# A change to a kernel

A Trainium2 kernel in raw Bass. Each change is traced through the code before it is run; then its result is given, and at the end why.

## The inputs

The reference program's inputs, by name, type and shape:

~~~text
x: float32 [4, 32, 32, 768]
L0_conv_Wqkv: float32 [768, 2304]
L0_conv_Wproj: float32 [768, 768]
L0_conv_bproj: float32 [768]
L0_conv_rel_pos_h: float32 [63, 64]
L0_conv_rel_pos_w: float32 [63, 64]
L1_conv_qkv_w: float32 [768, 2304]
L1_conv_qkv_b: float32 [2304]
L1_conv_proj_w: float32 [768, 768]
L1_conv_proj_b: float32 [768]
L1_conv_rel_pos_h: float32 [95, 64]
L1_conv_rel_pos_w: float32 [95, 64]
~~~

## The kernel

This version passes the check below. Parts that the changes do not touch are left out, as marked.

~~~python
from contextlib import ExitStack
import concourse.bass as bass
from concourse import mybir
F32 = mybir.dt.float32
F32R = mybir.dt.float32r
ALU = mybir.AluOpType
ACT = mybir.ActivationFunctionType
AX_X = mybir.AxisListType.X
P = 128
LAYERS, B, HW, C = 2, 4, 32, 768
S = HW * HW
HEADS, HD = 12, 64
PAIRS = HEADS // 2
CT = C // P
GROUPS = 32
HALF = 512
WC = 256
QKV_CHUNKS, PROJ_CHUNKS = 3 * C // WC, C // WC
CHUNKS = QKV_CHUNKS + PROJ_CHUNKS
SCALE = HD ** -0.5
EPS = 1e-5
STEPS = 8
AHEAD = 2
PROBS = 4
BA, BB, BH, BW = 4, 2, 8, 16
CHANNELS = slice(0, P, 2)
REL_W, REL_H = slice(1, P, 4), slice(3, P, 8)
MAX_ROW = 7
MAX_REL = [slice(1, P, 4), slice(3, P, 4)]
SET = 4
VH, VL = STEPS * (HD + 1), STEPS * HD
VHEAD = VH + VL
REL_BANKS = (0, 1, 2, 3, 6, 7)
ROWS = HW // 2
RECIPS = 2 * 16 * PAIRS
K_PLACE = (2, 2, 0, 1, 3, 2)
V_PLACE = (0, 1, 2, 3, 0, 3)
FIRST_MAX = {(3, 4): (0, 0), (3, 5): (0, 1), (4, 0): (0, 2), (5, 0): (0, 3), (4, 1): (0, 4), (5, 1): (0, 5), (4, 2): (0, 6),
             (5, 2): (0, 7), (5, 3): (1, 0), (4, 4): (1, 1), (4, 5): (1, 2), (5, 4): (1, 3)}
V_ORDER = [(d, k) for d in range(4) for k in range(CT)] + [(d, k) for k in range(4) for d in (4, 5)] + [
    (d, k) for d in (4, 5) for k in (4, 5)]
STAGED = [("q", m) for m in range(CT)] + [("k", 0), ("r", 0), ("r", 1), ("k", 1), ("r", 2), ("k", 2), ("r", 3), ("k", 3),
# ... lines 43 to 50 stand in the diff
            return ctx.enter_context(nc.sbuf_tensor(name, shape, dt))
        def sem(name):
            return ctx.enter_context(nc.semaphore(name))
        sums_dram = nc.dram_tensor("sums_scratch", (LAYERS * B, HEADS, S), F32, kind="Internal").ap()
        recips_dram = nc.dram_tensor("recips_scratch", (LAYERS * B, HEADS, S), F32, kind="Internal").ap()
        split_dram = {what: nc.dram_tensor(what + "_scratch", (PAIRS, P, 2, S), F32, kind="Internal").ap() for what in "qkr"}
        PART = {"q": (1, 0), "k": (0, 1), "r": (0, 1)}
        col_dram = nc.dram_tensor("col_scratch", (LAYERS, P, HW, P), F32, kind="Internal").ap()
        max_code_dram = nc.dram_tensor("max_code_scratch", (HD, S), F32, kind="Internal").ap()
        score_code_dram = nc.dram_tensor("score_code_scratch", (HD, S), F32, kind="Internal").ap()
        state = nc.dram_tensor("state_scratch", ((LAYERS + 1) * B, C, S), F32, kind="Internal").ap()
        R = sb("R", [P, 27 * S], F32R)
        def rtile(i, count=1):
            return R[:, i * S:(i + count) * S]
# ... lines 65 to 74 left out
        def wsplit(slot, low):
            o = (12 if slot else 15) * S + low * CT * WC
            return R[:, o:o + CT * WC].rearrange("p (k n) -> p k n", k=CT)
        col_table = rtile(18, 4).bitcast(F32).rearrange("p (a n) -> p a n", n=P)
        stage = [[rtile(23 + 2 * i + low) for low in range(2)] for i in range(2)]
        recip = sb("recip", [P, S])
        odd_out = sb("odd_out", [HD + 1, S])
        p32 = sb("p32", [P, 2, S])
        row_table = p32[:, :, :].rearrange("p u s -> p (u s)").rearrange("p (a n) -> p a n", n=2 * HW)
        with nc.sbuf_tensor("images", [P, HEADS * VHEAD], F32) as images:
            pass
        V = sb("V", [P, HEADS * VHEAD], F32R)
        v_heads = V[:, :].rearrange("p (h r) -> p h r", h=HEADS)
        xT = images[:, 0:CT * S].rearrange("p (m s) -> p m s", m=CT)
        qT = xT
        resid = images[:, 6 * VHEAD:6 * VHEAD + CT * S].rearrange("p (m s) -> p m s", m=CT)
        qTw = resid
        def v_high(h):
            return V[:, h * VHEAD:h * VHEAD + VH].rearrange("p (t c) -> p t c", c=HD + 1)
        def v_low(h):
            return V[:, h * VHEAD + VH:(h + 1) * VHEAD].rearrange("p (t c) -> p t c", c=HD)
        attn = sb("attn", [P, CT, S])
# ... lines 97 to 104 stand in the diff
        memb = sb("memb", [P, CT, GROUPS])
        membt = sb("membt", [GROUPS, CT, P])
        stats = sb("stats", [P, CT, 12])
        mv = sb("mv", [P, CT, 2])
        gstat = sb("gstat", [GROUPS, 4])
        cmean = sb("cmean", [P, CT])
        crstd = sb("crstd", [P, CT])
        dev = sb("dev", [P, CT])
        dev2 = sb("dev2", [P, CT])
        cvar = sb("cvar", [P, CT])
        nmax = sb("nmax", [P, 2, STEPS])
        nmax_all = sb("nmax_all", [P, SET, STEPS])
        rs = sb("rs", [P, 2 * S // P])
        ps = ctx.enter_context(nc.psum_tensor("ps", [P, 8, HALF], F32))
        def D(i):
            return ps[:, 2 * i:2 * i + 2, :].rearrange("p a n -> p (a n)")
        own = [slice(0, HD), slice(HD, P)]
        consts = sem("consts")
# ... lines 123 to 125 left out
        x_loaded = sem("x_loaded")
        resid_loaded = sem("resid_loaded")
        y_done = sem("y_done")
        copied = sem("copied")
        codes_copied = sem("codes_copied")
        w_loaded = [sem("w_loaded0"), sem("w_loaded1")]
        primed = sem("primed")
        gate = sem("gate")
# ... lines 134 to 149 left out
        stage_stored = [sem("stage_stored0"), sem("stage_stored1")]
# ... lines 151 to 155 left out
        vh_ready = sem("vh_ready")
        v_evac = sem("v_evac")
        ones_ready = sem("ones_ready")
        max_codes = [sem("max_codes0"), sem("max_codes1")]
        score_codes = [sem("score_codes0"), sem("score_codes1")]
        max_ops = [sem("max_ops0"), sem("max_ops1")]
        score_ops = [sem("score_ops0"), sem("score_ops1")]
        set_loaded = [[sem("set_loaded%d%d" % (e, i)) for i in range(2)] for e in range(2)]
        bias_loaded = [[sem("bias_loaded%d%d" % (e, i)) for i in range(2)] for e in range(2)]
        row_loaded = [sem("row_loaded0"), sem("row_loaded1")]
# ... lines 166 to 172 stand in the diff
        lo_ready = sem("lo_ready")
        pv_done = sem("pv_done")
        out_taken = sem("out_taken")
        out_moved = sem("out_moved")
        sum_stored = [sem("sum_stored0"), sem("sum_stored1")]
        rs_loaded = sem("rs_loaded")
        rs_ready = sem("rs_ready")
        rs_stored = sem("rs_stored")
        recip_loaded = sem("recip_loaded")
        an_ready = sem("an_ready")
# ... lines 183 to 188 left out
        def stage_at(what, m):
            z = STAGED.index((what, m))
            return z, [stage[z % 2][i] for i in PART[what]]
        def stage_free(engine, lb, z):
            engine.wait_ge(stage_stored[z % 2], 16 * (NSTAGED // 2 * lb + z // 2) + 16)
        def bias_out(op, r, on_act):
            at = 2 * (r % ROWS)
            bank = ps[:, REL_BANKS[r % len(REL_BANKS)], 0:2 * CT * HW]
            if r < ROWS:
                a, h = at // BH, at % BH
                out = bias_rows[0:2 * HW, :, :].rearrange("p m (a b n) -> p m a b n", a=BA, b=BB)[:, :, a, :, h * BW:(h + 2) * BW]
                in_ = bank[0:2 * HW].rearrange("p (m b n) -> p m b n", m=CT, b=BB)
            else:
                b, w = at // BW, at % BW
                out = bias_rows[2 * HW:P, :, :].rearrange("p m (a n) -> p (m a) n", a=BA)[:, :, b * BH * BW:(b + 1) * BH * BW]
                out = out.rearrange("p m (h w) -> p m h w", h=BH)[:, :, :, w:w + 2]
                in_ = bank[2 * HW:P].rearrange("p (i m h) -> p m h i", i=2, h=BH)
            return op(out, in_, ACT.Copy) if on_act else op(out, in_)
        @block.sync
        def _(sp):
            for j in range(CT):
                sp.dma_start(first_x[:, j, :], x[0, j * P:(j + 1) * P, :]).then_inc(first_loaded[j], 16)
            def load_chunk(n, layer, j):
                sp.wait_ge(ws_ready, CHUNKS * n + j + 1)
                sp.sem_inc(gate, 1)
                w, c0 = (wqkv, j * WC) if j < QKV_CHUNKS else (wproj, (j - QKV_CHUNKS) * WC)
                src = w[bass.ds(layer, 1), :, c0:c0 + WC].rearrange("a (k p) n -> p (a k) n", p=P)
                sp.dma_start(wraw[:, j % 2, :, :], src).then_inc(w_loaded[j % 2], 16)
            def store_split(lb, what, m):
                z = STAGED.index((what, m))
                sp.wait_ge(lo_staged, NSTAGED * lb + z + 1)
                sp.sem_inc(gate, 1)
                sp.dma_start(split_dram[what][m].rearrange("r l s -> r (l s)"),
                             rtile(23 + 2 * (z % 2), 2).bitcast(F32)).then_inc(stage_stored[z % 2], 16)
            def high_rows(what, p, first, count):
                return split_dram[what][bass.ds(p, 1), first:first + count, PART[what][0], :].rearrange("a r s -> r (a s)")
            def both_rows(what, p, first, count):
                return split_dram[what][bass.ds(p, 1), first:first + count].rearrange("a r l s -> (a r l) s")
            def load_max_ops(e, p):
                sp.dma_start(Qm[e][CHANNELS, :].bitcast(F32), high_rows("q", p, e * HD, HD)).then_inc(max_ops[e], 16)
                for kind in range(2):
                    sp.dma_start(Qm[e][MAX_REL[kind], :].bitcast(F32),
                                 high_rows("r", p, (2 * kind + e) * HW, HW)).then_inc(max_ops[e], 16)
# ... lines 232 to 238 left out
            def load_score_codes(e):
                sp.dma_start(K1[e][1:P:2, :].bitcast(F32), score_code_dram).then_inc(score_codes[e], 16)
            def load_bias_rows(e, p, a, done):
                first = SET * e + 2 * (a % 2)
                rows = both_rows("r", p, e * HW + a * BH, BH).rearrange("r (a s) -> r a s", a=1)
                sp.dma_start(ring.bitcast(F32)[REL_H, first:first + 2, :], rows.to_broadcast([2 * BH, BB, S])).then_inc(done, 16)
            def load_set(e, p):
                dst = ring.bitcast(F32)[:, SET * e:SET * (e + 1), :]
                src = split_dram["q"][bass.ds(p, 1), e * HD:(e + 1) * HD, PART["q"][0], :].rearrange("a r s -> r a s")
                sp.dma_start(dst[CHANNELS], src.to_broadcast([HD, SET, S])).then_inc(set_loaded[e][0], 16)
                for i in range(2):
                    src = split_dram["r"][bass.ds(p, 1), (2 + e) * HW:(3 + e) * HW].rearrange("a (b r) l s -> (r l) (a b) s", b=BB)
                    sp.dma_start(dst[REL_W, 2 * i:2 * i + 2], src).then_inc(set_loaded[e][i], 16)
                    load_bias_rows(e, p, i, set_loaded[e][i])
            def next_bias_rows(e, p, n, a):
                sp.wait_ge(sc_done, STEPS * n + 2 * a - 2)
                sp.sem_inc(gate, 1)
                load_bias_rows(e, p, a, bias_loaded[e][a - 2])
            def head_rows(dram, lb, h):
                return dram[bass.ds(lb, 1), bass.ds(h, 1), :].rearrange("a h s -> (a h) s")
            def pair_rows(dram, lb, p):
                return dram[bass.ds(lb, 1), bass.ds(2 * p, 2)].rearrange("a h s -> (a h s)").rearrange("(p n) -> p n", p=P)
            def even_sums(lb, p, g):
                sp.wait_ge(out_taken, 4 * g + 4)
                sp.sem_inc(gate, 1)
                sp.dma_start(head_rows(sums_dram, lb, 2 * p),
                             attn[HD:HD + 1, bass.ds(p, 1), :].rearrange("p a s -> p (a s)")).then_inc(sum_stored[0], 16)
            def odd_sums(lb, p, g):
                sp.wait_ge(out_taken, 4 * g + 6)
                sp.sem_inc(gate, 1)
                sp.dma_start(head_rows(sums_dram, lb, 2 * p + 1), odd_out[HD:HD + 1, :]).then_inc(sum_stored[1], 16)
                sp.wait_ge(sum_stored[0], 16 * g + 32)
                sp.sem_inc(gate, 1)
                sp.dma_start(attn[HD:P, bass.ds(p, 1), :].rearrange("p a s -> p (a s)"), odd_out[0:HD, :]).then_inc(out_moved, 16)
            def load_sums(lb, p, g):
                sp.wait_ge(sum_stored[1], 16 * g + 32)
                sp.sem_inc(gate, 1)
                sp.dma_start(rs[:, :], pair_rows(sums_dram, lb, p)).then_inc(rs_loaded, 16)
            def store_recips(lb, p, g):
                sp.wait_ge(rs_ready, g + 1)
                sp.sem_inc(gate, 1)
                sp.dma_start(pair_rows(recips_dram, lb, p), rs[:, :]).then_inc(rs_stored, 16)
            def load_recips(lb, p, g):
                sp.wait_ge(rs_stored, 16 * g + 16)
                sp.sem_inc(gate, 1)
                sp.wait_ge(an_ready, g + 1)
                sp.sem_inc(gate, 1)
                for e in range(2):
                    sp.dma_start(recip[own[e], :], head_rows(recips_dram, lb, 2 * p + e).to_broadcast([HD, S])).then_inc(recip_loaded, 16)
            def pair(lb, p, first=False, max_ahead=True, last=False):
# ... lines 289 to 291 left out
                if first:
                    sp.wait_ge(v_dead, CT * (lb + 1))
                    sp.sem_inc(gate, 1)
                    load_score_codes(1)
                load_score_ops(1, p)
                if not first:
                    odd_sums(lb, p - 1, g - 1)
                next_bias_rows(0, p, n, 3)
                if not first:
                    load_sums(lb, p - 1, g - 1)
                if not last:
# ... lines 303 to 314 stand in the diff
                if not last:
                    sp.wait_ge(sc_done, STEPS * (n + 1))
                    sp.sem_inc(gate, 1)
                    load_set(0, p + 1)
                next_bias_rows(1, p, n + 1, 2)
                if not last:
                    load_score_ops(0, p + 1)
                even_sums(lb, p, g)
                next_bias_rows(1, p, n + 1, 3)
                if max_ahead:
                    sp.wait_ge(max_done, STEPS * (n + 3))
                    sp.sem_inc(gate, 1)
                    load_max_ops(0, p + 2)
                if not last:
                    sp.wait_ge(sc_done, STEPS * (n + 2))
# ... lines 330 to 340 stand in the diff
            sp.dma_start(max_code_dram, code_max).then_inc(codes_copied, 16)
            sp.dma_start(score_code_dram, code_score).then_inc(codes_copied, 16)
            sp.dma_start(state[0:1], x[0:1]).then_inc(copied, 16)
            sp.wait_ge(codes_copied, 48)
            sp.sem_inc(gate, 1)
            with sp.Fori(0, LAYERS * B) as lb:
                layer = lb // B
# ... lines 348 to 354 stand in the diff
                for m in range(CT):
                    store_split(lb, "q", m)
                    if m % 2:
                        load_chunk(lb, layer, m // 2 + 4)
                store_split(lb, "k", 0)
                store_split(lb, "r", 0)
                store_split(lb, "r", 1)
                load_max_codes(0)
                load_score_codes(0)
                sp.wait_ge(stage_stored[0], 16 * (NSTAGED // 2 * lb + 4) + 16)
                sp.sem_inc(gate, 1)
                sp.wait_ge(stage_stored[1], 16 * (NSTAGED // 2 * lb + 4) + 16)
                sp.sem_inc(gate, 1)
# ... lines 368 to 370 left out
                load_chunk(lb, layer, 7)
                for m in range(2, CT):
                    store_split(lb, "r", m)
                    store_split(lb, "k", m)
                    if m == 3:
                        load_chunk(lb, layer, 8)
                load_chunk(lb, layer, 9)
                ahead = (lb + 1) % B
                sp.dma_start(state[bass.ds(ahead, 1)], x[bass.ds(ahead, 1)]).then_inc(copied, 16)
                sp.wait_ge(v_done, (CT - 1) * lb + 4)
                sp.sem_inc(gate, 1)
                load_max_codes(1)
                load_max_ops(1, 0)
                load_chunk(lb, layer, 10)
                sp.wait_ge(v_dead, CT * lb + 2)
                sp.sem_inc(gate, 1)
                load_set(0, 0)
                sp.wait_ge(max_done, STEPS * (HEADS * lb + 1))
                sp.sem_inc(gate, 1)
                load_max_ops(0, 1)
                for i in range(2):
                    sp.wait_ge(stage_stored[i], 16 * NSTAGED // 2 * (lb + 1) + 16)
                    sp.sem_inc(gate, 1)
                sp.wait_ge(v_dead, CT * lb + 4)
                sp.sem_inc(gate, 1)
# ... lines 396 to 404 left out
                store_recips(lb, PAIRS - 1, g - 1)
                load_recips(lb, PAIRS - 1, g - 1)
                sp.wait_ge(pv_done, STEPS * HEADS * (lb + 1) + PROBS)
                sp.sem_inc(gate, 1)
                sp.dma_start(resid, state[bass.ds(lb, 1)].rearrange("a (m p) s -> p (a m) s", p=P)).then_inc(resid_loaded, 16)
                following = (lb + 1) % (LAYERS * B) // B
                load_chunk(lb + 1, following, 0)
                load_chunk(lb + 1, following, 1)
                for m in range(CT):
                    sp.wait_ge(y_evac, CT * (lb + 1) + m + 1)
# ... lines 415 to 420 stand in the diff
        def _(pe):
            def three(out, a, b, first, last):
                pe.matmul(out, a[0], b[0], start=first, stop=False)
                pe.matmul(out, a[0], b[1], start=False, stop=False)
                return pe.matmul(out, a[1], b[0], start=False, stop=last)
            def weights_step(slot, m, k, dst):
                cols = slice(m * P, (m + 1) * P)
                for half in range(2):
                    toks = slice(half * HALF, (half + 1) * HALF)
                    last = three(dst[:, toks], (wsplit(slot, 0)[:, k, cols], wsplit(slot, 1)[:, k, cols]),
                                 (xh[k][:, toks], xl[k][:, toks]), k == 0, k == CT - 1)
                return last
            def token_group(slot, half, k, dst):
                for i in range(4):
                    toks = slice((4 * half + i) * P, (4 * half + i + 1) * P)
                    last = three(dst[:, i * WC:(i + 1) * WC], (xh[k][:, toks], xl[k][:, toks]),
                                 (wsplit(slot, 0)[:, k, :], wsplit(slot, 1)[:, k, :]),
                                 k == 0 and i % 2 == 0, k == CT - 1 and i % 2 == 1)
                return last
            def max_tile(e, g, n, j, spare=False, start=False):
                if j == 0:
# ... lines 442 to 463 stand in the diff
                        pe.wait_ge(bias_loaded[e][u // 2 - 2], 16 * (g + 1))
                    if guarded:
                        pe.wait_ge(probs_ready, 2 * s - 2)
                ks = slice(u * P, (u + 1) * P)
                for half in range(2):
                    qs = slice(half * HALF, (half + 1) * HALF)
                    out = D(u % 2)[:, qs]
                    if part == 0:
                        pe.matmul(out, K1[e][:, ks], ring[:, SET * e + u % 4, qs], start=True, stop=False)
                    else:
                        last = pe.matmul(out, K2[e][:, ks], Q2[e][:, qs], start=False, stop=True)
                if part == 1:
                    last.then_inc(sc_done, 1)
            def values(h, n, u, s, part):
                vh, vl = v_high(h), v_low(h)
                if part < 2:
                    if part == 0:
                        pe.wait_ge(probs_ready, 2 * (s + 1))
                    if u == 0:
                        pe.wait_ge(out_taken, 2 * n + part + 1)
                    qs = slice(part * HALF, (part + 1) * HALF)
                    pe.matmul(ps[0:HD + 1, 6 + part, :], vh[:, u, :], Ph[u % PROBS][:, qs], start=(u == 0), stop=False)
                    pe.matmul(ps[0:HD, 6 + part, :], vl[:, u, :], Ph[u % PROBS][:, qs], start=False, stop=False)
                else:
                    pe.wait_ge(lo_ready, s + 3)
                    for half in range(2):
                        qs = slice(half * HALF, (half + 1) * HALF)
                        last = pe.matmul(ps[0:HD + 1, 6 + half, :], vh[:, u, :], Pl[u % PROBS][:, qs], start=False, stop=(u == STEPS - 1))
                    last.then_inc(pv_done, 1)
            def pair(lb, p, last_pair):
                g = PAIRS * lb + p
                for t in range(2 * STEPS):
                    e, u = t // STEPS, t % STEPS
                    n, s = 2 * g + e, 2 * STEPS * g + t
                    f = (t + AHEAD) // STEPS
                    part = 0
                    for what in ORDER[u]:
                        if what in "ABC":
# ... lines 502 to 512 stand in the diff
                                max_tile(h % 2, g + h // 2, 2 * g + h, (u - LATE) % STEPS)
            def group_sums(n, value):
                if value == 0:
                    pe.wait_ge(aggr_ready, CT * (n + 1))
                else:
                    pe.wait_ge(norm_dve, 7 * n + 5)
                for c in range(CT):
                    moving = cvar[:, c:c + 1] if value else mv[:, c, 0:1]
                    last = pe.matmul(ps[0:GROUPS, 6, value:value + 1], memb[:, c, :], moving, start=(c == 0), stop=(c == CT - 1))
                last.then_inc(norm_pe, 1)
            def group_spread(n, value):
                if value == 0:
                    pe.wait_ge(norm_dve, 7 * n + 1)
                else:
                    pe.wait_ge(norm_pool, n + 1)
# ... lines 528 to 534 stand in the diff
            with pe.Fori(0, LAYERS * B) as lb:
                def qk_tile(m, dst):
                    if m % 2 == 0:
                        pe.wait_ge(ws_ready, CHUNKS * lb + m // 2 + 3)
                    for k in range(CT):
                        if m == 0:
                            pe.wait_ge(xs_ready, CT * lb + k + 1)
                        last = weights_step(m // 2 % 2, m % 2, k, dst)
                    last.then_inc(mt_done, 1)
                def bias_free(r):
                    pe.wait_ge(rel_dve if r % 2 else rel_act, ROWS * lb + r // 2 + 1)
                def bias_tile(r):
                    bank = ps[:, REL_BANKS[r % len(REL_BANKS)], 0:2 * CT * HW]
                    for i in range(2):
                        at = 2 * (r % ROWS) + i
                        if r < ROWS:
                            moving = qT.rearrange("p m (a b h w) -> p m a b h w", a=BA, b=BB, h=BH)[:, :, at // BH, :, at % BH, :]
                            out = bank[0:2 * HW].rearrange("p (m b i w) -> p m b i w", m=CT, b=BB, i=2)[:, :, :, i, :]
                            table = row_table[:, at, :]
                        else:
                            moving = qTw.rearrange("p m (w h) -> p m w h", w=HW)[:, :, at, :]
                            out = bank[:, i * CT * HW:(i + 1) * CT * HW].rearrange("p (m h) -> p m h", m=CT)
# ... lines 557 to 569 left out
                for r in range(HW):
# ... lines 571 to 577 left out
                bias_free(HW - 2)
                bias_free(HW - 1)
# ... lines 580 to 584 left out
                n0 = HEADS * lb
                for d, k in V_ORDER:
                    j = CT + d // 2
                    if d % 2 == 0 and k == 0:
                        pe.wait_ge(ws_ready, CHUNKS * lb + j + 3)
                    if k == 0 and d < 4:
                        pe.wait_ge(lo_staged, NSTAGED * lb + STAGED.index(("k", (2, 3, 5, 4)[d])) + 1)
                    elif k == 0:
                        pe.wait_ge(v_evac, CT * lb + (1 if d == 4 else 4))
                    last = token_group(j % 2, d % 2, k, D(V_PLACE[d]))
                    if d == CT - 1:
                        last.then_inc(v_dead, 1)
                    elif k == CT - 1:
                        last.then_inc(v_done, 1)
                    if (d, k) in FIRST_MAX:
                        h, tile = FIRST_MAX[d, k]
                        if (h, tile) == (0, 0):
                            pe.wait_ge(max_codes[0], 16 * (lb + 1))
                            pe.wait_ge(v_evac, CT * lb + 3)
# ... lines 604 to 611 stand in the diff
                    if u == 1:
                        pe.wait_ge(max_taken, STEPS * (n0 + 1) + 4)
                    for part in range(2):
                        scores(0, PAIRS * lb, n0, u, None, part, guarded=False)
# ... lines 616 to 622 stand in the diff
                pe.wait_ge(probs_ready, 2 * STEPS * HEADS * (lb + 1))
                def y_step(m, k):
                    last = weights_step((m // 2 + 1) % 2, m % 2, k, D(m % 3))
                    if m == CT - 1:
                        last.then_inc(y_dead, 1)
                    elif k == CT - 1:
                        last.then_inc(y_done, 1)
                for m in range(3):
                    if m % 2 == 0:
                        pe.wait_ge(ws_ready, CHUNKS * lb + QKV_CHUNKS + m // 2 + 3)
                    for k in range(CT - 1):
                        if m == 0:
                            pe.wait_ge(al_ready, CT * lb + k + 1)
                        if m == 2:
                            if k == 0:
                                pe.wait_ge(out_taken, 2 * HEADS * (lb + 1) + 2)
# ... lines 639 to 644 left out
                for m in range(3, CT):
                    if m % 2 == 0:
                        pe.wait_ge(ws_ready, CHUNKS * lb + QKV_CHUNKS + m // 2 + 3)
# ... lines 648 to 651 left out
        def _(act):
            def copy(out, in_):
                return act.activation(out, in_, ACT.Copy)
            def w_high(n, j):
                act.wait_ge(w_loaded[j % 2], 16 * (CHUNKS // 2 * n + j // 2 + 1))
                copy(wsplit(j % 2, 0), wraw[:, j % 2, :, :]).then_inc(wh_ready, 1)
            def exps(u, s):
                act.wait_ge(sc_done, s + 1)
                act.wait_ge(lo_ready, s + 1)
                act.activation(p32[:, u % 2, :], D(u % 2), ACT.Exp, scale=SCALE).then_inc(probs_ready, 1)
                act.wait_ge(pv_done, s + 1)
# ... lines 663 to 670 stand in the diff
                    dst = attn[0:HD + 1, bass.ds(p, 1), cols].rearrange("p a s -> p (a s)")
                else:
                    dst = odd_out[0:HD + 1, cols]
                    if half == 0:
                        act.wait_ge(sum_stored[1], 16 * g + 16)
                        act.wait_ge(out_moved, 16 * g + 16)
                copy(dst, ps[0:HD + 1, 6 + half, :]).then_inc(out_taken, 1)
            def attn_high(c):
                act.activation(xh[c], attn[:, c, :], ACT.Identity, bias=vb[:, c:c + 1]).then_inc(ah_ready, 1)
            def x_high(n, k, xT=xT):
                act.wait_ge(xn_ready, CT * n + k + 1)
                copy(xh[k], xT[:, k, :]).then_inc(xh_ready, 1)
# ... lines 683 to 699 left out
            def pair(lb, p, last_pair):
                g = PAIRS * lb + p
                for t in range(2 * STEPS):
                    e, u = t // STEPS, t % STEPS
                    s = 2 * STEPS * g + t
                    if not (last_pair and t + AHEAD >= 2 * STEPS):
                        exps((t + AHEAD) % STEPS, s + AHEAD)
                    if u == LATE and not (last_pair and e == 1):
                        load_row(1 - e, 2 * g + e + 1)
                    if u == STEPS - 1:
                        act.wait_ge(pv_done, s + 1 + PROBS)
                        for half in range(2):
                            out_half(e, p, g, half)
                    if last_pair and t == 5:
                        act.wait_ge(max_done, STEPS * HEADS * (lb + 1))
                        w_high(lb, QKV_CHUNKS)
                    if last_pair and t in (8, 10, 12, 14):
# ... lines 717 to 720 left out
                    if last_pair and t == 14:
# ... lines 722 to 726 left out
            with act.Fori(0, LAYERS * B) as lb:
# ... lines 728 to 736 left out
                for r in range(0, HW, 2):
                    act.wait_ge(rel_done, HW * lb + r + 1)
# ... lines 739 to 750 left out
                for d in range(CT):
                    if d == CT - 2:
                        act.wait_ge(v_dead, CT * lb + 2)
                        load_row(0, HEADS * lb)
# ... lines 755 to 757 left out
                for u in range(AHEAD):
                    exps(u, STEPS * HEADS * lb + u)
                for i in range(2):
                    act.wait_ge(stage_stored[i], 16 * NSTAGED // 2 * (lb + 1) + 16)
# ... lines 762 to 764 left out
                act.wait_ge(pv_done, STEPS * HEADS * (lb + 1) + PROBS)
                act.wait_ge(an_ready, PAIRS * (lb + 1))
                attn_high(4)
                act.wait_ge(an_ready, PAIRS * (lb + 1) + 1)
                attn_high(5)
                act.wait_ge(y_done, (CT - 1) * lb + 2)
                w_high(lb, QKV_CHUNKS + 2)
                act.wait_ge(y_done, (CT - 1) * lb + 4)
                w_high(lb + 1, 0)
                for k in range(CT):
                    act.wait_ge(y_dead, CT * lb + k + 2)
                    x_high(lb + 1, k)
        @block.vector
# ... lines 778 to 784 stand in the diff
                dve.tensor_reduce(nmax[:, e, j:j + 1], D(1) if spare and j % 2 else D(2), AX_X, ALU.max, negate=True).then_inc(max_taken, 1)
            def max_all(e, n):
# ... lines 787 to 795 stand in the diff
                dve.tensor_tensor(Pl[u % PROBS], p32[:, u % 2, :], Ph[u % PROBS], ALU.subtract).then_inc(lo_ready, 1)
            def normalise_pair(lb, p):
                g = PAIRS * lb + p
                dve.wait_ge(recip_loaded, 32 * (g + 1))
                dve.wait_ge(out_moved, 16 * (g + 1) + 16)
                tile = attn[:, bass.ds(p, 1), :].rearrange("p a s -> p (a s)")
                dve.tensor_tensor(tile, tile, recip[:, :], ALU.mult).then_inc(an_ready, 1)
            def attn_low(lb, c):
                dve.wait_ge(ah_ready, CT * lb + c + 1)
                dve.scalar_tensor_tensor(xl[c], attn[:, c, :], vb[:, c:c + 1], xh[c], ALU.add, ALU.subtract).then_inc(al_ready, 1)
# ... lines 806 to 808 left out
            def pair(lb, p, last_pair, first_pair=False):
                g = PAIRS * lb + p
                for t in range(2 * STEPS):
                    e, u = t // STEPS, t % STEPS
                    n, s = 2 * g + e, 2 * STEPS * g + t
                    if u == LATE and not (last_pair and e == 1):
                        row(1 - e, g + e, n + 1)
                    h = e + (1 if u < LATE else 2)
                    if not (last_pair and h > 1):
                        max_take(h % 2, 2 * g + h, (u - LATE) % STEPS)
                        if u == LATE - 1:
                            max_all(h % 2, 2 * g + h)
                    if not (last_pair and t + AHEAD >= 2 * STEPS):
                        low((t + AHEAD) % STEPS, s + AHEAD)
# ... lines 823 to 826 left out
                    if last_pair and t in (8, 10, 12, 14):
                        attn_low(lb, t // 2 - 4)
            def x_stats(n, c, xT=xT):
                for half in range(2):
                    dve.bn_stats(stats[:, c, 6 * half:6 * half + 6], xT[:, c, half * HALF:(half + 1) * HALF]).then_inc(stat_ready, 1)
            def x_aggregate(n):
                dve.wait_ge(stat_ready, 2 * CT * (n + 1))
                dve.sem_inc(gate, 1)
                for c in range(CT):
                    dve.bn_aggr(mv[:, c, :], stats[:, c, :]).then_inc(aggr_ready, 1)
            def means_in(n):
                dve.wait_ge(norm_pe, 4 * n + 1)
                dve.tensor_copy(gstat[:, 0:1], ps[0:GROUPS, 6, 0:1]).then_inc(norm_dve, 1)
            def deviations(n):
                dve.wait_ge(norm_pe, 4 * n + 2)
                dve.tensor_copy(cmean[:, :], ps[:, 7, 0:CT]).then_inc(norm_dve, 1)
# ... lines 843 to 848 left out
            def variances_in(n):
                dve.wait_ge(norm_pe, 4 * n + 3)
                dve.tensor_scalar(gstat[:, 1:2], ps[0:GROUPS, 6, 1:2], EPS, None, ALU.add).then_inc(norm_dve, 1)
            def spread_in(n):
                dve.wait_ge(norm_pe, 4 * n + 4)
                dve.tensor_copy(crstd[:, :], ps[:, 7, CT:2 * CT]).then_inc(norm_dve, 1)
            def x_norm(n, c, xT=xT):
                if c == 0:
                    dve.wait_ge(norm_dve, 7 * (n + 1))
                dve.tensor_scalar(xT[:, c, :], xT[:, c, :], cmean[:, c:c + 1], crstd[:, c:c + 1],
                                  ALU.subtract, ALU.mult).then_inc(xn_ready, 1)
            def x_low(n, k, xT=xT):
                dve.wait_ge(xh_ready, CT * n + k + 1)
                dve.tensor_tensor(xl[k], xT[:, k, :], xh[k], ALU.subtract).then_inc(xs_ready, 1)
# ... lines 863 to 869 left out
            def query_split(lb, m):
# ... lines 871 to 878 left out
                for b in range(BB):
                    src = qT[:, m, :].rearrange("p (a b n) -> p a b n", a=BA, b=BB)[:, :, b, :].rearrange("p a (h w) -> p a h w", h=BH)
                    dst = qTw[:, m, b * BW * HW:(b + 1) * BW * HW].rearrange("p (w a h) -> p a h w", a=BA, h=BH)
                    dve.tensor_copy(dst, src).then_inc(qw_ready, 1)
# ... lines 883 to 885 left out
                dve.scalar_tensor_tensor(tiles[1], D(K_PLACE[m]), qkb[:, CT + m:CT + m + 1], tiles[0],
                                         ALU.add, ALU.subtract).then_inc(lo_staged, 1)
            def bias_low(lb, m):
                z, tiles = stage_at("r", m)
                dve.wait_ge(hi_staged, 2 * CT * lb + z - CT + 1)
                dve.tensor_tensor(tiles[1], bias_rows[:, m, :], tiles[0], ALU.subtract).then_inc(lo_staged, 1)
            def value_low(lb, d):
                dve.wait_ge(vh_ready, CT * lb + d + 1)
                t0, h0 = d % 2 * 4, d // 2 * 4
                high = v_heads[:, h0:h0 + 4, 0:VH].rearrange("p h (t c) -> p t h c", c=HD + 1)[:, t0:t0 + 4, :, 0:HD]
# ... lines 896 to 902 stand in the diff
            x_aggregate(0)
            means_in(0)
            deviations(0)
            variances_in(0)
            spread_in(0)
            for c in range(CT):
                x_norm(0, c, first_x)
            for k in range(CT):
                x_low(0, k, first_x)
            with dve.Fori(0, LAYERS * B) as lb:
# ... lines 913 to 916 left out
                for r in range(1, HW, 2):
                    dve.wait_ge(rel_done, HW * lb + r + 1)
# ... lines 919 to 925 left out
                n0 = HEADS * lb
                for d in range(3):
                    value_low(lb, d)
                max_take(0, n0, 0, spare=True)
                max_take(0, n0, 1, spare=True)
                value_low(lb, 3)
                for j in range(2, STEPS):
                    max_take(0, n0, j, spare=True)
                max_all(0, n0)
                row(0, PAIRS * lb, n0)
                for j in range(3):
                    max_take(1, n0 + 1, j, spare=True)
                value_low(lb, 4)
                max_take(1, n0 + 1, 3, spare=True)
                value_low(lb, 5)
                max_take(1, n0 + 1, 4)
                low(0, STEPS * HEADS * lb)
                low(1, STEPS * HEADS * lb + 1)
# ... lines 944 to 949 left out
                dve.wait_ge(x_loaded, 16 * n)
# ... lines 951 to 972 left out
        def _(pool):
            pool.memset(gstat[:, 3:4], -0.5).then_inc(primed, 1)
            pool.wait_ge(primed, 1)
            def w_low(lb, j):
                pool.wait_ge(wh_ready, CHUNKS * lb + j + 1)
                pool.tensor_tensor(wsplit(j % 2, 1), wraw[:, j % 2, :, :], wsplit(j % 2, 0), ALU.subtract).then_inc(ws_ready, 1)
            def inverse_deviation(n):
# ... lines 980 to 982 left out
                pool.sem_inc(gate, 1)
            w_low(0, 0)
            inverse_deviation(0)
            with pool.Fori(0, LAYERS * B) as lb:
                for j in range(1, 7):
                    w_low(lb, j)
                pool.wait_ge(rel_done, HW * (lb + 1))
                pool.wait_ge(lo_staged, NSTAGED * lb + CT)
                pool.sem_inc(gate, 1)
# ... lines 992 to 996 left out
                for j in range(QKV_CHUNKS + 2, CHUNKS):
                    w_low(lb, j)
                w_low(lb + 1, 0)
def kernel(x, L0_conv_Wqkv, L0_conv_Wproj, L0_conv_bproj, L0_conv_rel_pos_h, L0_conv_rel_pos_w,
           L1_conv_qkv_w, L1_conv_qkv_b, L1_conv_proj_w, L1_conv_proj_b, L1_conv_rel_pos_h, L1_conv_rel_pos_w):
    import numpy as np
    import concourse.bacc as bacc
    from concourse.bass_utils import run_bass_kernel_spmd
    def f(a):
        return np.asarray(a)
    at = np.arange(HW)
    window = at[:, None] - at[None, :] + HW - 1
    by_row = np.zeros((LAYERS, P, HW, 2 * HW), np.float32)
    by_col = np.zeros((LAYERS, P, HW, P), np.float32)
    for l, (rh, rw) in enumerate(((L0_conv_rel_pos_h, L0_conv_rel_pos_w), (L1_conv_rel_pos_h, L1_conv_rel_pos_w))):
        for e in range(2):
            by_row[l, e * HD:(e + 1) * HD, :, e * HW:(e + 1) * HW] = f(rh)[window].transpose(2, 0, 1)
            by_col[l, e * HD:(e + 1) * HD, :, (2 + e) * HW:(3 + e) * HW] = f(rw)[window].transpose(2, 0, 1)
    qkv_b = np.stack([np.zeros(3 * C, np.float32), f(L1_conv_qkv_b)])
    block = np.arange(S)
    a, b, h, w = block // (BB * BH * BW), block // (BH * BW) % BB, block // BW % BH, block % BW
    one = np.float32(1 / SCALE)
    code_max = np.zeros((P, S), np.float32)
    code_max[MAX_REL[0]] = (at[:, None] == a * BH + h) * one
    code_max[MAX_REL[1]] = (at[:, None] == b * BW + w) * one
    code_score = np.zeros((P, S), np.float32)
    code_score[REL_H] = (np.arange(2 * BH)[:, None] // 2 == h) * one
    code_score[REL_W] = (np.arange(2 * BW)[:, None] // 2 == w) * one
    code_score[MAX_ROW] = 1
    group = np.arange(C) // (C // GROUPS)
    member = (group[:, None] == np.arange(GROUPS)).astype(np.float32)
    arrays = {
        "x": np.ascontiguousarray(f(x).reshape(B, BA, BH, BB, BW, C).transpose(0, 5, 1, 3, 2, 4)).reshape(B, C, S),
        "wqkv": np.stack([f(L0_conv_Wqkv), f(L1_conv_qkv_w)]),
        "wproj": np.stack([f(L0_conv_Wproj), f(L1_conv_proj_w)]),
        "qk_bias": np.ascontiguousarray(qkv_b[:, :2 * C].reshape(LAYERS, 2 * CT, P).transpose(0, 2, 1)),
        "v_bias": np.ascontiguousarray(qkv_b[:, 2 * C:].reshape(LAYERS, CT, P).transpose(0, 2, 1)),
        "proj_bias": np.ascontiguousarray(np.stack([f(L0_conv_bproj), f(L1_conv_proj_b)]).reshape(LAYERS, CT, P).transpose(0, 2, 1)),
        "by_row": by_row,
# ... lines 1036 to 1042 stand in the diff
    nc = bacc.Bacc("TRN2", target_bir_lowering=False, num_devices=1, dynamic_dma_scratch_size=8192)
    ins = [nc.dram_tensor(f"in_{k}", a.shape, mybir.dt.from_np(a.dtype), kind="ExternalInput").ap() for k, a in arrays.items()]
    out = nc.dram_tensor("result", (LAYERS * B, C, S), F32, kind="ExternalOutput").ap()
    two_layers(nc, *ins, out)
    r = run_bass_kernel_spmd(nc, [{f"in_{k}": a for k, a in arrays.items()}], core_ids=[0])
    y = r.results[0]["result"][(LAYERS - 1) * B:].reshape(B, C, BA, BB, BH, BW).transpose(0, 2, 4, 3, 5, 1)
    return np.ascontiguousarray(y).reshape(B, HW, HW, C)
~~~

## The check

Each version is built for the chip and then run in the instruction-level simulator with its race detector on. The run must end, and the outputs must be finite and agree with the reference within bounds. A version can fail by a data race, a semaphore race, a deadlock, NaN or inf, wrong values, a read of memory that it has not written, or a refusal by the build. The simulator fills memory that was never written with NaN and refuses most reads of bytes that still belong to an earlier tile.

## Change 1, to the kernel above

~~~diff
--- before.py
+++ after.py
@@ -43,8 +43,8 @@
                                           ("r", 4), ("k", 4), ("r", 5), ("k", 5)]
 NSTAGED = len(STAGED)
 LATE = 3
-ORDER = ["SSMABC"] * LATE + ["SSARBCM", "SSABMC"] + ["SSMABC"] * 3
-def two_layers(nc, x, wqkv, wproj, qk_bias, v_bias, proj_bias, by_row, by_col, code_max, code_score, ident, member, member_t,
+ORDER = ["SSMABC"] * STEPS
+def two_layers(nc, x, wqkv, wproj, qk_bias, v_bias, proj_bias, by_row, by_col, code_max, code_score, member, member_t,
                result):
     with ExitStack() as ctx:
         def sb(name, shape, dt=F32):
@@ -97,8 +97,8 @@
         bias_rows = attn
         first_x = attn
         wraw = sb("wraw", [P, 2, CT, WC])
-        idt = sb("idt", [P, P])
-        rowf = sb("rowf", [SET * STEPS, P], F32R)
+        turned = sb("turned", [P, SET * STEPS])
+        rowf = sb("rowf", [P, SET * STEPS], F32R)
         qkb = sb("qkb", [P, 2 * CT])
         vb = sb("vb", [P, CT])
         projb = sb("projb", [P, CT])
@@ -166,7 +166,7 @@
         max_done = sem("max_done")
         max_taken = sem("max_taken")
         max_spread = sem("max_spread")
-        row_done = sem("row_done")
+        row_turned = sem("row_turned")
         row_ready = sem("row_ready")
         sc_done = sem("sc_done")
         probs_ready = sem("probs_ready")
@@ -303,12 +303,6 @@
                     sp.wait_ge(max_done, STEPS * (n + 2))
                     sp.sem_inc(gate, 1)
                     load_max_ops(1, p + 1)
-                else:
-                    sp.wait_ge(pv_done, STEPS * (HEADS * lb + 6) + PROBS)
-                    sp.sem_inc(gate, 1)
-                    sp.wait_ge(copied, 16 * (lb + 2))
-                    sp.sem_inc(gate, 1)
-                    sp.dma_start(xT[:, :, :], state[bass.ds(lb + 1, 1)].rearrange("a (m p) s -> p (a m) s", p=P)).then_inc(x_loaded, 16)
                 if not first:
                     store_recips(lb, p - 1, g - 1)
                     load_recips(lb, p - 1, g - 1)
@@ -330,11 +324,17 @@
                     sp.sem_inc(gate, 1)
                     load_set(1, p + 1)
                 else:
+                    sp.wait_ge(pv_done, STEPS * (HEADS * lb + 6) + PROBS)
+                    sp.sem_inc(gate, 1)
+                    sp.wait_ge(copied, 16 * (lb + 2))
+                    sp.sem_inc(gate, 1)
+                    sp.dma_start(xT[:, :, :], state[bass.ds(lb + 1, 1)].rearrange("a (m p) s -> p (a m) s", p=P)).then_inc(x_loaded, 16)
                     load_chunk(lb, lb // B, QKV_CHUNKS + 2)
             load_chunk(0, 0, 0)
-            for dst, src in ((memb, member), (membt, member_t), (idt, ident)):
+            for dst, src in ((memb, member), (membt, member_t)):
                 sp.dma_start(dst[tuple([slice(None)] * len(dst.shape))], src).then_inc(consts, 16)
             load_chunk(0, 0, 1)
+            load_chunk(0, 0, 2)
             sp.wait_ge(xs_ready, CT)
             sp.sem_inc(gate, 1)
             sp.dma_start(col_dram, by_col).then_inc(codes_copied, 16)
@@ -348,7 +348,6 @@
                 sp.dma_start(qkb[:, :], qk_bias[bass.ds(layer, 1)].rearrange("a p m -> p (a m)")).then_inc(small, 16)
                 sp.dma_start(vb[:, :], v_bias[bass.ds(layer, 1)].rearrange("a p m -> p (a m)")).then_inc(small, 16)
                 sp.dma_start(projb[:, :], proj_bias[bass.ds(layer, 1)].rearrange("a p m -> p (a m)")).then_inc(small, 16)
-                load_chunk(lb, layer, 2)
                 sp.dma_start(row_table, by_row[bass.ds(layer, 1)].rearrange("a p r n -> p (a r) n")).then_inc(tables, 16)
                 sp.dma_start(col_table, col_dram[bass.ds(layer, 1)].rearrange("a p r n -> p (a r) n")).then_inc(tables, 16)
                 load_chunk(lb, layer, 3)
@@ -415,6 +414,7 @@
                     sp.sem_inc(gate, 1)
                     for dst in (state[bass.ds(lb + B, 1), m * P:(m + 1) * P, :], result[bass.ds(lb, 1), m * P:(m + 1) * P, :]):
                         sp.dma_start(dst.rearrange("a p s -> p (a s)"), resid[:, m, :]).then_inc(stored, 16)
+                load_chunk(lb + 1, following, 2)
             sp.wait_ge(stored, 32 * CT * LAYERS * B + 16)
             sp.sem_inc(gate, 1)
         @block.tensor
@@ -442,22 +442,16 @@
                     pe.wait_ge(max_ops[e], 64 * (g + 1))
                 if not (start and j < 2):
                     pe.wait_ge(max_taken, STEPS * n + j - (1 if spare else 0))
-                if j == 0 and not start:
-                    pe.wait_ge(row_ready, n)
                 dst = D(1) if spare and j % 2 else D(2)
                 for half in range(2):
                     ks = slice(half * HALF, (half + 1) * HALF)
                     last = pe.matmul(dst[:, ks], Qm[e][:, j * P:(j + 1) * P], Km[e][:, ks], start=True, stop=True)
                 last.then_inc(max_done, 1)
-            def max_row(n):
-                pe.wait_ge(max_spread, n + 1)
-                pe.matmul(ps[0:SET * STEPS, 4, 0:P], nmax_all[:, :, :].rearrange("p v t -> p (v t)"), idt[:, :],
-                          start=True, stop=True).then_inc(row_done, 1)
             def scores(e, g, n, u, s, part, guarded=True):
                 if part == 0:
                     if u == 0:
                         pe.wait_ge(score_ops[e], 48 * (g + 1))
-                        pe.wait_ge(row_loaded[e], 16 * (g + 1 + e))
+                        pe.wait_ge(row_loaded[e], 64 * (g + 1 + e))
                     if u in (0, 2):
                         pe.wait_ge(set_loaded[e][u // 2], (48 - 8 * u) * (g + 1))
                     if u in (4, 6):
@@ -502,11 +496,10 @@
                             values(2 * p + e, n, u, s, "ABC".index(what))
                         elif what == "S":
                             if not (last_pair and f == 2):
+                                if p == 0 and t + AHEAD == STEPS and part == 0:
+                                    pe.wait_ge(score_codes[1], 16 * (lb + 1))
                                 scores(f % 2, g + f // 2, 2 * g + f, (t + AHEAD) % STEPS, s + AHEAD, part)
                                 part += 1
-                        elif what == "R":
-                            if not (last_pair and e == 1):
-                                max_row(n + 1)
                         else:
                             h = e + (1 if u < LATE else 2)
                             if not (last_pair and h > 1):
@@ -528,7 +521,7 @@
                 for c in range(CT):
                     last = pe.matmul(ps[:, 7, CT * value + c:CT * value + c + 1], membt[:, c, :], gstat[:, 2 * value:2 * value + 1], start=True, stop=True)
                 last.then_inc(norm_pe, 1)
-            pe.wait_ge(consts, 48)
+            pe.wait_ge(consts, 32)
             for value in range(2):
                 group_sums(0, value)
                 group_spread(0, value)
@@ -604,8 +597,6 @@
                         if (h, tile) == (1, 0):
                             pe.wait_ge(max_codes[1], 16 * (lb + 1))
                         max_tile(h, PAIRS * lb, n0 + h, tile, spare=True, start=(h == 0))
-                    if (d, k) == (4, 3):
-                        max_row(n0)
                 pe.wait_ge(v_evac, CT * lb + 5)
                 pe.wait_ge(score_codes[0], 16 * (lb + 1))
                 for u in range(AHEAD):
@@ -616,7 +607,6 @@
                 max_tile(1, PAIRS * lb, n0 + 1, 4)
                 pe.wait_ge(v_evac, CT * (lb + 1))
                 pe.wait_ge(ones_ready, lb + 1)
-                pe.wait_ge(score_codes[1], 16 * (lb + 1))
                 pe.sem_inc(gate, 1)
                 for p in range(PAIRS):
                     pair(lb, p, p == PAIRS - 1)
@@ -663,8 +653,10 @@
                 act.activation(Ph[u % PROBS], D(u % 2), ACT.Exp, scale=SCALE).then_inc(probs_ready, 1)
             def load_row(e, n):
                 act.wait_ge(row_ready, n + 1)
-                act.dma_start(R[MAX_ROW:MAX_ROW + 1, SET * e * S:SET * (e + 1) * S].bitcast(F32),
-                              rowf[:, :].bitcast(F32)).then_inc(row_loaded[e], 16)
+                to = R[MAX_ROW:MAX_ROW + 1, SET * e * S:SET * (e + 1) * S].bitcast(F32).rearrange("o (t n) -> o t n", n=P)
+                for b in range(P // HW):
+                    rows = slice(b * HW, (b + 1) * HW)
+                    act.dma_start(to[:, :, rows], rowf[rows, :].bitcast(F32)).then_inc(row_loaded[e], 16)
             def out_half(e, p, g, half):
                 cols = slice(half * HALF, (half + 1) * HALF)
                 if e == 0:
@@ -778,7 +770,7 @@
         def _(dve):
             for ring_sem, free in ((ws_ready, 2), (lo_ready, 2), (pv_done, PROBS), (out_taken, 2), (y_dead, 1), (y_evac, CT),
                                    (stored, 16), (sum_stored[0], 16), (sum_stored[1], 16), (out_moved, 16), (an_ready, 1),
-                                   (stage_stored[0], 16), (stage_stored[1], 16), (row_loaded[1], 16)):
+                                   (stage_stored[0], 16), (stage_stored[1], 16), (row_loaded[1], 64)):
                 dve.sem_inc(ring_sem, free)
             def max_take(e, n, j, spare=False):
                 dve.wait_ge(max_done, STEPS * n + j + 1)
@@ -787,9 +779,11 @@
                 dve.wait_ge(max_taken, STEPS * (n + 1))
                 dve.tensor_copy(nmax_all[:, :, :], nmax[:, e:e + 1, :].to_broadcast([P, SET, STEPS])).then_inc(max_spread, 1)
             def row(e, g, n):
-                dve.wait_ge(row_done, n + 1)
-                dve.wait_ge(row_loaded[1 - e], 16 * (g + 1))
-                dve.tensor_copy(rowf[:, :], ps[0:SET * STEPS, 4, 0:P]).then_inc(row_ready, 1)
+                dve.wait_ge(max_spread, n + 1)
+                dve.transpose(turned[:, :], nmax_all[:, :, :].rearrange("p v t -> p (v t)")).then_inc(row_turned, 1)
+                dve.wait_ge(row_turned, n + 1)
+                dve.wait_ge(row_loaded[1 - e], 64 * (g + 1))
+                dve.tensor_copy(rowf[:, :], turned[:, :]).then_inc(row_ready, 1)
             def low(u, s):
                 dve.wait_ge(probs_ready, 2 * (s + 1))
                 dve.wait_ge(pv_done, s + 1)
@@ -896,7 +890,6 @@
                 dst = v_heads[:, h0:h0 + 4, VH:VHEAD].rearrange("p h (t c) -> p t h c", c=HD)[:, t0:t0 + 4]
                 dve.tensor_tensor(dst, D(V_PLACE[d]).rearrange("p (t h c) -> p t h c", t=4, h=4), high,
                                   ALU.subtract).then_inc(v_evac, 1)
-            dve.wait_ge(consts, 48)
             for c in range(CT):
                 dve.wait_ge(first_loaded[c], 16)
                 x_stats(0, c, first_x)
@@ -1036,7 +1029,6 @@
         "by_col": by_col,
         "code_max": np.ascontiguousarray(code_max[1::2]),
         "code_score": np.ascontiguousarray(code_score[1::2]),
-        "ident": np.eye(P, dtype=np.float32),
         "member": np.ascontiguousarray(member.reshape(CT, P, GROUPS).transpose(1, 0, 2)) / np.float32(C // GROUPS),
         "member_t": np.ascontiguousarray(member.T.reshape(GROUPS, CT, P)),
     }
~~~

### Trace

1. The diff, in order.
- `ORDER` becomes eight times `"SSMABC"`. The `R` step goes, and at u=3 and u=4 the `M` moves ahead of `A`.
- `ident` leaves the signature, the constants list and `arrays`.
- `idt` goes. `turned` [128,32] F32 comes, and `rowf` turns from [32,128] to [128,32].
- `row_done` becomes `row_turned`.
- In SP `pair`, the load of `xT` moves from the middle of the last pair to its end.
- `consts` totals 32. DVE's wait on it goes.
- `load_chunk(.., 2)` moves from the loop head to before the loop and to the end of each trip.
- `max_tile` loses its `row_ready` wait. `max_row` (PSUM bank 4) goes.
- `row_loaded` counts 64 per load: four DMAs, and a priming of 64.
- PE's wait on `score_codes[1]` moves into `pair`.
- DVE `row` transposes `nmax_all` into `turned`, then copies to `rowf`.

2. Arguments and space. `two_layers(nc, *ins, out)` passes dict order: ..., `code_score`, `member`, `member_t`, then `out`. The signature now reads the same. SBUF per partition loses 512 B (`idt`) and 384 B (`rowf`) and gains 128 B, so it shrinks.

3. Does the transpose give the same row? `nmax_all` holds at partition p, column v*8+t, the value nmax[p,t]. The Trainium skill's VectorE page says that the DVE transpose works on independent 32x32 blocks, not a full 128x128. So `turned[32b+c, i] = nmax_all[32b+i, c]`. `load_row` sends `rowf[32b:32b+32, :]` to `to[:, :, 32b:32b+32]`, with t=c and n=32b+i. The element for c=v*8+t and token 32b+i lands at v*1024 + t*128 + 32b+i. The old [32,128] `rowf`, flattened, put c at c*128 + token, which is the same place. Blocks b=0..3 cover all 128 tokens. The block limit is exactly what the four DMAs undo.

4. Operand legality. The transpose has F32 SBUF input and output, both [128,32] from partition 0, with both dimensions multiples of 32. The copy writes F32R from F32. The DMA has destination [1,32,32] in one partition, stepping only along the row, and source [32,32] with dim 0 the partitions. Both sides are bitcast to F32, so nothing is cast. The element counts agree at 1024; the old DMA likewise paired [1,4096] with [32,128].

5. Same-engine hazards on DVE. The VectorE page warns that a DVE read after a DVE write needs a semaphore. `max_all` increments `max_spread`, and `row` waits `max_spread >= n+1` before the transpose. The transpose increments `row_turned`, and the copy follows `row_turned >= n+1`. Those counts rise once per head in order, so both hold. The next `max_all` overwrites `nmax_all` only after that `row_turned` wait, so the transpose has finished reading.
Can the transpose for n+1 overwrite `turned` while the copy for n still reads it? The `row_loaded` wait stands after the transpose, so it does not help. But between them DVE runs `low` for head n, which waits `probs_ready`. That follows scores of head n, which waited `row_loaded`, which followed `row_ready` of the copy. The order holds by that chain, across trips too.

6. `row_loaded` counts. `row(0, PAIRS*lb, n0)` waits `row_loaded[1] >= 64*(6lb+1)`: 64 primed plus 6lb loads. In pair g with e=0, `row(1, g, ..)` waits `row_loaded[0] >= 64*(g+1)`: g+1 loads issued. With e=1, `row(0, g+1, ..)` waits `row_loaded[1] >= 64*(g+2)`: priming plus g+1 loads. PE waits `64*(g+1+e)`, which is 64 for g=0, e=0 and 128 for e=1. Each target is the full sum of all DMAs issued so far, and the next load on that semaphore needs a later `row_ready`. So four DMAs sharing one semaphore cannot make a partial sum pass. The last pair skips e=1 in both `row` and `load_row`, so the counts stay equal.

7. The ring row at partition 7. `load_row` for head n+1 runs after ACT's `exps` waited `sc_done` through head n, u=5, so the readers of head n-1 are finished. `REL_H` (3, 11, ...), `REL_W` (1, 5, ...) and the even channels do not include 7, and the four new DMAs write disjoint columns.

8. The dropped `row_ready` wait in `max_tile`. Its visible object was bank 4, inside `D(2)`, which the old `row` read. No access of `row` to PSUM remains. Tile 0 of head n still waits `max_taken >= 8n` (8n-1 with `spare`). With `spare`, tile 7 went to `D(1)` and tile 6 to `D(2)`, so 8n-1 takes free `D(2)`. `nmax[:, e, :]` is rewritten two heads later, after DVE itself waited `max_spread`. This closes.

9. The new `ORDER`. At u=3, `M` is tile 0 of head n+2 and waits `max_taken >= 8(n+2)`. DVE takes the last tile of head n+1 in its u=2 step, from PE's `M` at u=2. At u=4 PE waits for tile 0's take; DVE reaches it after `row` at u=3, which needs only `max_spread`, `row_turned` and an older `row_loaded`. No PE step is awaited in `row` any more. Operand loads: `max_ops[0]` for p+1 is issued in SP pair p-1 after `max_done >= 8(2g+1)`; `max_ops[1]` after head 2g+1's tiles, finished at e=0, u=2, and needed at e=1, u=3. No cycle.

10. `score_codes[1]`. The first read of `K1[1]` by `scores` is head 1, u=0, at t=6 (f=1), part 0. The moved wait fires at `p == 0 and t + AHEAD == STEPS and part == 0`, just before it. SP issues that load after `v_dead >= 6(lb+1)`, already met by PE's V groups. Later pairs follow in PE order. This closes.

11. `load_chunk(.., 2)`. Before the loop it waits `ws_ready >= 3`: two primed plus chunk 0. Pool does `w_low(0, 0)` before `inverse_deviation(0)`. ACT's lines before the loop are left out, but normalised `x` needs Pool's later step, so chunk 0's conversion cannot wait on it without the old code stalling. The constants are issued earlier. At the end of trip lb it waits 12(lb+1)+3, that is chunk 0 of lb+1, whose load is already issued. For lb=7 the target is 99: 2+96+1, reached by `w_low(lb+1, 0)`. `following` is the right layer. `wraw[0]` is free because Pool's read precedes that count, and `w_loaded[0]` for chunk 0 was consumed before. The table loads still come after this wait in SP order.

12. The later `xT` load. It keeps both waits, `pv_done >= 8(12lb+6)+4` and `copied >= 16(lb+2)`. Heads 0 to 5 cover 6*1032 = 6192 columns, and `xT` takes 6144, so its space is dead. Ahead of it SP now waits `out_taken >= 4g+4` (ACT, t=7) and `sc_done` through head n+1, u=3. The printed wait `dve.wait_ge(x_loaded, 16 * n)` stands after the prologue's `low` calls; the lines between are left out, but by position they hold the pairs. None of SP's preceding waits would then need that DVE wait.

13. `consts`. Two loads give 32 and PE waits 32. In the printed lines `memb` and `membt` are read only by PE; DVE read none of the removed `idt`. DVE's missing wait frees nothing unsafe.

14. Weighing. No fault was found. The riskiest new access is the four-part `rowf` DMA after a blockwise transpose. It is closed in layout by `to[:, :, rows]` and in reuse by `dve.wait_ge(row_loaded[1 - e], 64 * (g + 1))`. What remains open lies in left-out lines around `x_loaded` and ACT's start. The forecast is a pass.

Verdict before the run: it passes the check (chance of passing: 85 in 100).

### Result

The version failed with a semaphore race.

~~~text
SemaphoreRace: The program ends on core 0 but no engine of the core is ordered after these semaphore increments. Wait for each on core 0 before the program ends (a plain Pool drain also waits for Pool's own DMAs):
  semaphore $114 w_loaded0: SP (I-1028) (incremented it to 800)
~~~

## Trying a fix

The message says that the program ends with nothing ordered after the increment of `w_loaded0` to 800. Even chunks count there: six per trip over eight trips is 48, and `load_chunk(lb + 1, following, 0)` in the last trip makes 49, or 784. ACT's `w_high(lb + 1, 0)` waits for exactly that. The change adds `load_chunk(lb + 1, following, 2)` at the end of every trip. At lb=7 it is the fiftieth load, 16 * 50 = 800, and no ninth trip converts it. Some engine must be ordered after the increment to 800 before the end, here by a wait for it. SP issued the load, so the wait belongs after its loop, beside the wait on `stored`; the prefetch stays. The other moved or resized DMA counts, `x_loaded`, `row_loaded`, `consts` and `score_codes[1]`, still have printed waits.

~~~diff
--- before.py
+++ after.py
@@ -416,4 +416,6 @@
                         sp.dma_start(dst.rearrange("a p s -> p (a s)"), resid[:, m, :]).then_inc(stored, 16)
                 load_chunk(lb + 1, following, 2)
+            sp.wait_ge(w_loaded[0], 16 * (CHUNKS // 2 * LAYERS * B + 2))
+            sp.sem_inc(gate, 1)
             sp.wait_ge(stored, 32 * CT * LAYERS * B + 16)
             sp.sem_inc(gate, 1)
~~~

The new target is 16 * (6 * 8 + 2) = 800, the full sum of all loads on `w_loaded[0]`, so SP ends ordered after the last one. The load needs only `ws_ready` 99, already passed by SP, so the wait cannot deadlock, and no buffer or other count that is waited for changes. The remaining risk is a fault that the end-of-program check hid, such as wrong values from the block transpose; the layout recount speaks against it. Chance of passing: 90 in 100.

The patched version passed the check.

The run confirms that a wait for 800 on `w_loaded[0]` leaves no increment unordered; the patched version was not run on a chip. The patch cures the fault and gives up nothing of the change, though the last trip still loads a chunk 2 that nothing reads. The printed lines alone do not show that `x_loaded` is fully awaited: `dve.wait_ge(x_loaded, 16 * n)` is printed, but the value of `n` is not. The passing run reported no race on it.

## Why change 1 failed

The rule comes from the message: some engine must be ordered after every DMA's increment before the program ends. SP's closing wait on `stored` counts DMAs that were all issued before this one, so it gives no order after this one. In the original kernel chunk 2 was loaded inside its own trip, so none was loaded for a ninth trip.

Nothing in the printed program uses the data of that last load. Whether a DMA that outlives the program would harm a chip was not run.

The trace in hindsight. Step 11 went wrong. It reached the very load, "For lb=7 the target is 99", and checked the wait before it, the layer and the free `wraw` slot, but never asked who waits for the DMA's own increment. It silently assumed that a prefetch is always consumed by a following trip, although `act.Fori(0, LAYERS * B)` ends at `lb = 7`.

Step 14 then wrongly reported no fault: it named the `rowf` DMAs as the riskiest access, called them closed, and left open only left-out lines around `x_loaded` and ACT's start. The layout and `row_loaded` arithmetic of steps 3 and 6 recount correctly, and the patched version keeps those lines.

To carry over. When a load is moved from the head of a loop to a prefetch at its end, total the semaphore after the last trip and check that some engine is ordered after that total before the program ends.
